# Ordering the GpSimd constant fills, and filling the bf16 row buffers through a 4-byte view, in a pipelined cross-attention and FFN kernel in raw Bass

A Trainium2 kernel in raw Bass, reviewed for correctness before it was run.

## The reference

~~~python
import numpy as np
import jax
import jax.numpy as jnp
def _softmax(x, axis=-1):
    return jax.nn.softmax(x, axis=axis)
def _gelu(x):
    return jax.nn.gelu(x, approximate=True)
def _silu(x):
    return jax.nn.silu(x)
def _sigmoid(x):
    return jax.nn.sigmoid(x)
def _layernorm(x, axis=-1, eps=1e-05):
    m = jnp.mean(x, axis=axis, keepdims=True)
    v = jnp.var(x, axis=axis, keepdims=True)
    return (x - m) / jnp.sqrt(v + eps)
def _scatter_add(tgt, idx, src, axis=0):
    return tgt.at[idx].add(src)
def _segment_sum(src, seg, n):
    return jax.ops.segment_sum(src, seg, n)
kernel_name = 'mk_xattn_ffn_d1_seqx_r4_735e3a'
def setup_inputs(seed: int=0):
    np.random.seed(seed)
    _w = jnp.asarray
    def _rec_inputs():
        import jax
        import jax.numpy as jnp
        _rk = jax.random.key(seed)
        x = 0.0002417 + 0.9998 * jax.random.normal(jax.random.fold_in(_rk, 1), (64, 128, 256), jnp.float32)
        _lenS = 128 - jax.random.randint(jax.random.fold_in(_rk, 7), (64,), 0, max(1, 128 // 4) + 1, jnp.int32)
        _lenS2 = 128 - jax.random.randint(jax.random.fold_in(_rk, 8), (64,), 0, max(1, 128 // 4) + 1, jnp.int32)
        _ctx_1024P = jax.random.normal(jax.random.fold_in(_rk, 11), (64, 16, 256), jnp.float32)
        _ctx_1024c = jax.random.dirichlet(jax.random.fold_in(_rk, 511), 0.3 * jnp.ones((16,), jnp.float32), (64, 128))
        _ctx_1024t = jnp.einsum('bsk,bkd->bsd', _ctx_1024c, _ctx_1024P)
        _ctx_1024t = _ctx_1024t * jax.lax.rsqrt(jnp.mean(jnp.square(_ctx_1024t)) + 1e-12) * 0.953939
        ctx_1024 = 7.22013e-05 + 1.00017 * (_ctx_1024t + 0.3 * jax.random.normal(jax.random.fold_in(_rk, 611), (64, 128, 256), jnp.float32))
        _validS = jnp.arange(128)[None, :] < _lenS[:, None]
        _validS2 = jnp.arange(128)[None, :] < _lenS2[:, None]
        _causal = jnp.tril(jnp.ones((128, 128), dtype=bool))
        mask_Bx1x1xS2_if1 = jnp.where(jnp.ones((64, 1, 1, 128), dtype=bool), 1, 0).astype(jnp.int32)
        return (x, ctx_1024, mask_Bx1x1xS2_if1)
    x, ctx_1024, mask_Bx1x1xS2_if1 = _rec_inputs()
    def _L0_xattn_setup():
        import jax, jax.numpy as jnp
        import numpy as np
        EMBED = 256
        HEADS = 16
        HEAD_DIM = EMBED // HEADS
        key = jax.random.key(seed)
        ks = jax.random.split(key, 12)
        N, L, E = (4, 512, EMBED)
        s = 1.0 / np.sqrt(E)
        return {'values': jax.random.normal(ks[0], (N, L, E), jnp.float32), 'keys': jax.random.normal(ks[1], (N, L, E), jnp.float32), 'query': jax.random.normal(ks[2], (N, L, E), jnp.float32), 'mask': jnp.ones((N, 1, 1, L), jnp.int32), 'Wv': jax.random.normal(ks[3], (E, E), jnp.float32) * s, 'bv': jnp.zeros((E,), jnp.float32), 'Wk': jax.random.normal(ks[4], (E, E), jnp.float32) * s, 'bk': jnp.zeros((E,), jnp.float32), 'Wq': jax.random.normal(ks[5], (E, E), jnp.float32) * s, 'bq': jnp.zeros((E,), jnp.float32), 'Wo': jax.random.normal(ks[6], (E, E), jnp.float32) * s, 'bo': jnp.zeros((E,), jnp.float32)}
    _L0_xattn_all = _L0_xattn_setup()
    _L0_xattn_in = {k: v for k, v in _L0_xattn_all.items() if k in ('Wv', 'bv', 'Wk', 'bk', 'Wq', 'bq', 'Wo', 'bo')}
    del _L0_xattn_all
    def _L0_ffn_setup():
        import jax, jax.numpy as jnp
        import numpy as np
        HIDDEN = 256
        INTER = 1024
        key = jax.random.key(seed)
        k1, k2, k3, k4, k5 = jax.random.split(key, 5)
        hidden_states = jax.random.normal(k1, (4, 512, HIDDEN), dtype=jnp.float32)
        W1 = jax.random.normal(k2, (HIDDEN, INTER), dtype=jnp.float32) * (1.0 / np.sqrt(HIDDEN))
        b1 = jax.random.normal(k3, (INTER,), dtype=jnp.float32) * 0.02
        W2 = jax.random.normal(k4, (INTER, HIDDEN), dtype=jnp.float32) * (1.0 / np.sqrt(INTER))
        b2 = jax.random.normal(k5, (HIDDEN,), dtype=jnp.float32) * 0.02
        return {'hidden_states': hidden_states, 'W1': W1, 'b1': b1, 'W2': W2, 'b2': b2}
    _L0_ffn_all = _L0_ffn_setup()
    _L0_ffn_in = {k: v for k, v in _L0_ffn_all.items() if k in ('W1', 'b1', 'W2', 'b2')}
    del _L0_ffn_all
    return {'x': x, 'ctx_1024': ctx_1024, 'mask_Bx1x1xS2_if1': mask_Bx1x1xS2_if1, 'L0_xattn_Wv': _L0_xattn_in['Wv'], 'L0_xattn_bv': _L0_xattn_in['bv'], 'L0_xattn_Wk': _L0_xattn_in['Wk'], 'L0_xattn_bk': _L0_xattn_in['bk'], 'L0_xattn_Wq': _L0_xattn_in['Wq'], 'L0_xattn_bq': _L0_xattn_in['bq'], 'L0_xattn_Wo': _L0_xattn_in['Wo'], 'L0_xattn_bo': _L0_xattn_in['bo'], 'L0_ffn_W1': _L0_ffn_in['W1'], 'L0_ffn_b1': _L0_ffn_in['b1'], 'L0_ffn_W2': _L0_ffn_in['W2'], 'L0_ffn_b2': _L0_ffn_in['b2']}
def reference(x, ctx_1024, mask_Bx1x1xS2_if1, L0_xattn_Wv, L0_xattn_bv, L0_xattn_Wk, L0_xattn_bk, L0_xattn_Wq, L0_xattn_bq, L0_xattn_Wo, L0_xattn_bo, L0_ffn_W1, L0_ffn_b1, L0_ffn_W2, L0_ffn_b2):
    import jax
    import jax.numpy as jnp
    def _L0_xattn_ref(values, keys, query, mask, Wv, bv, Wk, bk, Wq, bq, Wo, bo):
        import jax, jax.numpy as jnp
        import numpy as np
        EMBED = 256
        HEADS = 16
        HEAD_DIM = EMBED // HEADS
        N, L, E = values.shape
        H, D = (HEADS, HEAD_DIM)
        v = (values @ Wv + bv).reshape(N, L, H, D)
        k = (keys @ Wk + bk).reshape(N, L, H, D)
        q = (query @ Wq + bq).reshape(N, L, H, D)
        energy = jnp.einsum('nqhd,nkhd->nhqk', q, k)
        energy = jnp.where(mask == 0, jnp.float32(-1e+20), energy)
        attn = jax.nn.softmax(energy / np.sqrt(D), axis=3)
        out = jnp.einsum('nhqk,nkhd->nqhd', attn, v).reshape(N, L, E)
        return out @ Wo + bo
    def _L0_ffn_ref(hidden_states, W1, b1, W2, b2):
        import jax, jax.numpy as jnp
        import numpy as np
        HIDDEN = 256
        INTER = 1024
        h = jax.nn.relu(jnp.einsum('bsh,hi->bsi', hidden_states, W1) + b1)
        return jnp.einsum('bsi,ih->bsh', h, W2) + b2
    x = x + _L0_xattn_ref(ctx_1024, ctx_1024, _layernorm(x, axis=-1), mask_Bx1x1xS2_if1, L0_xattn_Wv, L0_xattn_bv, L0_xattn_Wk, L0_xattn_bk, L0_xattn_Wq, L0_xattn_bq, L0_xattn_Wo, L0_xattn_bo)
    x = x + _L0_ffn_ref(_layernorm(x, axis=-1), L0_ffn_W1, L0_ffn_b1, L0_ffn_W2, L0_ffn_b2)
    return x
_drawn_inputs = setup_inputs
def setup_inputs(seed=0):
    import zlib
    import numpy as np
    out = dict(_drawn_inputs(seed))
    spreads = {'L0_xattn_bv': (0.0, 0.1),
     'L0_xattn_bk': (0.0, 0.8),
     'L0_xattn_bq': (0.0, 0.377),
     'L0_xattn_bo': (0.0, 0.1)}
    factors = {'L0_ffn_b1': 5.457, 'L0_ffn_b2': 3.912}
    for name, (base, spread) in spreads.items():
        noise = np.random.default_rng([zlib.crc32(name.encode()), seed]).standard_normal(out[name].shape)
        drawn = base * np.exp(spread * noise) if base else spread * noise
        out[name] = jnp.asarray(drawn.astype(out[name].dtype))
    for name, factor in factors.items():
        out[name] = (out[name] * factor).astype(out[name].dtype)
    return out
~~~

## The kernel before

This version failed with a data race:

~~~text
RaceCondition: Serialization hazard (Pool instruction with Q7 core 6 writing SBUF partitions 96-111 then Pool instruction with Q7 core 0 writing SBUF partitions 96-111): the earlier instruction is Pool instruction #10 and engine Pool is only synchronized with Pool instructions through #6 when the current instruction issues; two Q7 cores both reading, or both writing, the same 16 SBUF partitions at the same time can corrupt data and hang the Pool engine (seen on trn2 hardware). Make the Pool engine wait for the earlier instruction's completion before it issues the current one.
Earlier instruction:
I-427 :  PL Memset out=[dt.float32@minus_half_set:[[2, 128], [1, 2]]] mode=Const constant=3204448256  update:S[consts_set]++1
Current instruction:
I-428 :  PL Memset out=[dt.bfloat16@q_rows0_set+393216:[[4096, 32], [1, 4096]]] mode=Const constant=16256  update:S[consts_set]++1
~~~

~~~python
import numpy as np
import concourse.bass as bass
from concourse import mybir
from contextlib import ExitStack
B, S, E, HEADS, F = 64, 128, 256, 16, 1024
D = E // HEADS
P = 128
GB = 2
T = GB * S
GROUPS = B // GB
KT = E // P
FT = F // P
HH = P // D
QUADS = HEADS // 4
EPS = 1e-5
MASKED = float(np.float32(-1e20))
SCORE_SCALE = 1.0 / float(np.sqrt(D))
PAIRS = ((0, 0), (0, 1), (1, 0), (0, 2), (1, 1), (2, 0))
ROWS_PRODUCTS = len(PAIRS) * D
ROWS_MASK = ROWS_PRODUCTS + 3
ROWS_MAX = ROWS_MASK + 3
def stage_lags():
    return {"N": 0, "A": 1, "B": 2, "C": 3, "F": 4}
LAG = stage_lags()
class Step:
    def __init__(self, pair, k, in_loop):
        self.pair, self.k, self.in_loop = pair, k, in_loop
    def has(self, stage):
        return self.in_loop or 0 <= self.k - LAG[stage] < GROUPS
    def before(self):
        return Step(self.pair, self.k - 1, self.in_loop)
    def parity(self, stage):
        return (self.k - LAG[stage]) % 2
    def group(self, stage):
        return self.pair * 2 + (self.k - LAG[stage])
    def count(self, stage, per, done):
        return self.pair * (2 * per) + (per * (self.k - LAG[stage]) + done)
    def count_alternate(self, stage, per, done):
        return self.pair * per + (per * ((self.k - LAG[stage]) // 2) + done)
def split3(value):
    parts, rest = [], np.float32(value)
    for _ in range(3):
        bits = np.array(rest, np.float32).view(np.uint32).astype(np.uint64)
        bits = ((bits + 0x7FFF + ((bits >> 16) & 1)) & 0xFFFF0000).astype(np.uint32)
        part = bits.view(np.float32)
        parts.append(float(part))
        rest = np.float32(rest - part)
    return parts
def build(nc, x, ctx_t, mask, wq, wk, wv, wo, w1, w2, bq, bk, bv, bo, b1, b2, out):
    fp32, f32r, bf16, i32 = mybir.dt.float32, mybir.dt.float32r, mybir.dt.bfloat16, mybir.dt.int32
    ALU, ACT, AX = mybir.AluOpType, mybir.ActivationFunctionType, mybir.AxisListType
    x_g = x.rearrange("(g j) p e -> g p j e", j=GB)
    out_g = out.rearrange("(g j) p e -> g p j e", j=GB)
    mask_g = mask.rearrange("(g j) a b k -> g (a b) (j k)", j=GB)
    ctx = ExitStack()
    with ctx:
        def sb(name, shape, dt=fp32):
            return ctx.enter_context(nc.sbuf_tensor(name, shape, dt))
        def sem(name):
            return ctx.enter_context(nc.semaphore(name))
        w_cols = {"wq": KT * E, "wk": KT * E, "wv": KT * E, "wo": KT * E, "w1": KT * F, "w2": FT * E}
        w_raw = sb("w_raw", [P, sum(w_cols.values())])
        w_hi = {n: sb(f"{n}_hi", [P, c], f32r) for n, c in w_cols.items()}
        w_lo = {n: sb(f"{n}_lo", [P, c], f32r) for n, c in w_cols.items()}
        bq_col, bk_col, b1_col = sb("bq_col", [P, KT]), sb("bk_col", [P, KT]), sb("b1_col", [P, FT])
        bv_row, bo_row, b2_row = sb("bv_row", [P, 1, E]), sb("bo_row", [P, 1, E]), sb("b2_row", [P, 1, E])
        ident = sb("ident", [P, P])
        ident_bf = sb("ident_bf", [P, P], bf16)
        minus_half = sb("minus_half", [P, GB])
        x_in = [sb(f"x_in{i}", [P, GB, E]) for i in range(2)]
        n_stats, n_mv = sb("n_stats", [P, GB, 6]), sb("n_mv", [P, GB, 2])
        n_var, n_rstd = sb("n_var", [P, GB]), sb("n_rstd", [P, GB])
        xn = sb("xn", [P, GB, E])
        ctx_in = [sb(f"ctx_in{i}", [P, KT, T]) for i in range(2)]
        mask_in = [sb(f"mask_in{i}", [P, T], i32) for i in range(2)]
        keep = sb("keep", [P, T])
        mask_parts = sb("mask_parts", [1, 3, T], bf16)
        ctx_hi, ctx_lo = sb("ctx_hi", [P, KT, T], f32r), sb("ctx_lo", [P, KT, T], f32r)
        xnT_hi, xnT_lo = sb("xnT_hi", [P, KT, T], f32r), sb("xnT_lo", [P, KT, T], f32r)
        q_rest, k_rest = sb("q_rest", [P, KT, T]), sb("k_rest", [P, KT, T])
        q_parts, k_parts = sb("q_parts", [P, 3, KT, T], bf16), sb("k_parts", [P, 3, KT, T], bf16)
        q_rows = [sb(f"q_rows{i}", [P, HEADS, T], bf16) for i in range(2)]
        k_rows = [sb(f"k_rows{i}", [P, HEADS, T], bf16) for i in range(2)]
        v_ones = [sb(f"v_ones{i}", [P, GB, HEADS, 2 * D]) for i in range(2)]
        minus_max, max_rest = sb("minus_max", [P, HEADS]), sb("max_rest", [P, HEADS])
        max_parts = sb("max_parts", [P, 3, HEADS], bf16)
        max_rows = sb("max_rows", [3 * HEADS, S], bf16)
        probs = sb("probs", [P, HEADS, S])
        attn_raw = sb("attn_raw", [P, QUADS, T])
        numer, denom = sb("numer", [P, KT, T]), sb("denom", [P, KT, T])
        attn_hi, attn_lo = sb("attn_hi", [P, KT, T], f32r), sb("attn_lo", [P, KT, T], f32r)
        x_res, x2, x2_bias = sb("x_res", [P, GB, E]), sb("x2", [P, GB, E]), sb("x2_bias", [P, GB, E])
        c_stats, c_mv = sb("c_stats", [P, GB, 6]), sb("c_mv", [P, GB, 2])
        c_var, c_rstd = sb("c_var", [P, GB]), sb("c_rstd", [P, GB])
        x2n = sb("x2n", [P, GB, E])
        x2T_hi, x2T_lo = sb("x2T_hi", [P, KT, T], f32r), sb("x2T_lo", [P, KT, T], f32r)
        hid = [sb(f"hid{i}", [P, 2, T]) for i in range(2)]
        hid_hi, hid_lo = sb("hid_hi", [P, FT, T], f32r), sb("hid_lo", [P, FT, T], f32r)
        scores = [ctx.enter_context(nc.psum_tensor(f"scores{i}", [P, HEADS // 2, S], fp32)) for i in range(2)]
        attn_ps = ctx.enter_context(nc.psum_tensor("attn_ps", [P, QUADS, S], fp32))
        bank = {n: ctx.enter_context(nc.psum_tensor(f"bank_{n}", [P, 2, T], fp32)) for n in "ABC"}
        max_ps = attn_ps[:, :, :].rearrange("p a b -> p (a b)").bitcast(bf16)[0:3 * HEADS, 0:S]
        w_loaded, consts_loaded, w_split_hi, w_split = sem("w_loaded"), sem("consts_loaded"), sem("w_split_hi"), sem("w_split")
        ident_zeroed, consts_set = sem("ident_zeroed"), sem("consts_set")
        x_loaded, ctx_loaded = [sem("x_loaded0"), sem("x_loaded1")], [sem("ctx_loaded0"), sem("ctx_loaded1")]
        mask_loaded = [sem("mask_loaded0"), sem("mask_loaded1")]
        res_loaded, out_stored = sem("res_loaded"), sem("out_stored")
        n_bn, n_ag, n_var_done, n_pow = sem("n_bn"), sem("n_ag"), sem("n_var_done"), sem("n_pow")
        xn_done, xnT_mm, xnT_hi_done, xnT_lo_done = sem("xn_done"), sem("xnT_mm"), sem("xnT_hi_done"), sem("xnT_lo_done")
        keep_done, mask_parts_done = sem("keep_done"), sem("mask_parts_done")
        ctx_hi_done, ctx_lo_done = sem("ctx_hi_done"), sem("ctx_lo_done")
        q_mm, k_mm, v_mm = sem("q_mm"), sem("k_mm"), sem("v_mm")
        q_out, k_out, q_hi_done, k_hi_done = sem("q_out"), sem("k_out"), sem("q_hi_done"), sem("k_hi_done")
        q_split, k_split, v_done = sem("q_split"), sem("k_split"), sem("v_done")
        q_rows_in, k_rows_in = [sem("q_rows_in0"), sem("q_rows_in1")], [sem("k_rows_in0"), sem("k_rows_in1")]
        scores_mm, max_done, max_split, maxT_mm, max_rows_done = sem("scores_mm"), sem("max_done"), sem("max_split"), sem("maxT_mm"), sem("max_rows_done")
        max_rows_in, shifted_mm, probs_done, attn_mm, attn_out = sem("max_rows_in"), sem("shifted_mm"), sem("probs_done"), sem("attn_mm"), sem("attn_out")
        packed = sem("packed")
        recip_done, attn_norm, attn_split, o_mm = sem("recip_done"), sem("attn_norm"), sem("attn_split"), sem("o_mm")
        res_bias, x2_done, x2_bias_done = sem("res_bias"), sem("x2_done"), sem("x2_bias_done")
        c_bn, c_ag, c_var_done, c_pow = sem("c_bn"), sem("c_ag"), sem("c_var_done"), sem("c_pow")
        x2n_done, x2T_mm, x2T_hi_done, x2T_lo_done = sem("x2n_done"), sem("x2T_mm"), sem("x2T_hi_done"), sem("x2T_lo_done")
        hid_mm, hid_out, hid_hi_done, hid_lo_done = sem("hid_mm"), sem("hid_out"), sem("hid_hi_done"), sem("hid_lo_done")
        f_mm, y_done = sem("f_mm"), sem("y_done")
        act_passed, sp_passed, pool_passed, dve_passed, pe_passed = sem("act_passed"), sem("sp_passed"), sem("pool_passed"), sem("dve_passed"), sem("pe_passed")
        def alone(eng, passed, semaphore, value):
            if isinstance(value, int):
                if value > 0:
                    eng.wait_ge(semaphore, value)
            else:
                eng.wait_ge(semaphore, value)
                eng.sem_inc(passed, 1)
        FILLS = [("xnT", "A", "C", xnT_lo_done, 1), ("q", "A", "B", q_out, 1), ("f", "F", "A", y_done, 1),
                 ("k", "A", "C", k_out, 1), ("o", "C", "B", x2_done, 1), ("v", "A", "C", v_done, 1),
                 ("x2T", "C", "A", x2T_lo_done, 1), ("h0", "C", "B", hid_out, 4), ("h1", "C", "C", hid_out, 4),
                 ("h2", "C", "A", hid_out, 4), ("h3", "C", "B", hid_out, 4)]
        def bank_free(eng, st, name):
            names = [f[0] for f in FILLS]
            me = FILLS[names.index(name)]
            here = [(st, f) for f in FILLS[:names.index(name)] if f[2] == me[2] and st.has(f[1])]
            prev, back = st, []
            while not here and not back:
                prev = prev.before()
                if not prev.in_loop and prev.k < 0:
                    return
                back = [(prev, f) for f in FILLS if f[2] == me[2] and prev.has(f[1])]
            at, f = (here or back)[-1]
            done = 1 if f[4] == 1 else int(f[0][1:]) + 1
            eng.wait_ge(f[3], at.count(f[1], f[4], done))
        def over_steps(eng, run_step):
            full = LAG["F"]
            for k in range(full):
                run_step(Step(0, k, False))
            with eng.Fori(0, (GROUPS - full) // 2) as pair:
                run_step(Step(pair, full, True))
                run_step(Step(pair, full + 1, True))
            for k in range(GROUPS, GROUPS + full):
                run_step(Step(0, k, False))
        block = ctx.enter_context(nc.Block())
        @block.sync
        def _(sp):
            def load_group(st):
                group, par = st.group("N"), st.parity("N")
                if st.in_loop or st.k > 1:
                    alone(sp, sp_passed, xn_done, st.count("A", GB, 0))
                    alone(sp, sp_passed, ctx_lo_done, st.count("A", 1, 0))
                    alone(sp, sp_passed, keep_done, st.count("A", 1, 0))
                    alone(sp, sp_passed, mask_parts_done, st.count("A", 1, 0))
                sp.dma_start(x_in[par][:, :, :], x_g[group]).then_inc(x_loaded[par], 16)
                sp.dma_start(ctx_in[par][:, :, :], ctx_t[group]).then_inc(ctx_loaded[par], 16)
                sp.dma_start(mask_in[par][:, :], mask_g[group].to_broadcast((P, T))).then_inc(mask_loaded[par], 16)
            load_group(Step(0, 0, False))
            c0 = 0
            for n, w in (("wq", wq), ("wk", wk), ("wv", wv), ("wo", wo), ("w1", w1), ("w2", w2)):
                sp.dma_start(w_raw[:, c0:c0 + w_cols[n]], w).then_inc(w_loaded, 16)
                c0 += w_cols[n]
            for t, v in ((bq_col, bq), (bk_col, bk), (b1_col, b1)):
                sp.dma_start(t[:, :], v).then_inc(consts_loaded, 16)
            for t, v in ((bv_row, bv), (bo_row, bo), (b2_row, b2)):
                sp.dma_start(t[:, 0, :], v.to_broadcast((P, E))).then_inc(consts_loaded, 16)
            def run_step(st):
                if st.has("N") and (st.in_loop or st.k > 0):
                    load_group(st)
                if st.has("C"):
                    if st.in_loop or st.k > LAG["C"]:
                        alone(sp, sp_passed, x2_done, st.count("C", 1, 0))
                    sp.dma_start(x_res[:, :, :], x_g[st.group("C")]).then_inc(res_loaded, 16)
                if st.has("A"):
                    par = st.parity("A")
                    if st.in_loop or st.k > LAG["A"] + 1:
                        alone(sp, sp_passed, shifted_mm, st.count("B", 2 * GB, 0))
                    alone(sp, sp_passed, mask_parts_done, st.count("A", 1, 1))
                    for r in range(3):
                        sp.dma_start(k_rows[par][ROWS_PRODUCTS + r:ROWS_PRODUCTS + r + 1, :, :],
                                     mask_parts[0:1, r:r + 1, :].to_broadcast((1, HEADS, T))).then_inc(k_rows_in[par], 16)
                def max_rows_to_queries(j):
                    par = st.parity("B")
                    alone(sp, sp_passed, max_rows_done, st.count("B", GB, j + 1))
                    sp.dma_start(q_rows[par][ROWS_MASK:ROWS_MAX, :, j * S:(j + 1) * S],
                                 max_rows[:, :]).then_inc(max_rows_in, 16)
                if st.has("B"):
                    max_rows_to_queries(0)
                if st.has("A"):
                    par = st.parity("A")
                    alone(sp, sp_passed, q_split, st.count("A", 3, 3))
                    for n, (qp, _) in enumerate(PAIRS):
                        sp.dma_start(q_rows[par][n * D:(n + 1) * D, :, :].rearrange("d h t -> d (h t)"),
                                     q_parts[:, qp, :, :].rearrange("p a t -> p (a t)")).then_inc(q_rows_in[par], 16)
                if st.has("B"):
                    max_rows_to_queries(1)
                if st.has("F"):
                    alone(sp, sp_passed, y_done, st.count("F", 1, 1))
                    sp.dma_start(out_g[st.group("F")], x2_bias[:, :, :]).then_inc(out_stored, 16)
                if st.has("A"):
                    alone(sp, sp_passed, k_split, st.count("A", 3, 3))
                    for n, (_, kp) in enumerate(PAIRS):
                        sp.dma_start(k_rows[par][n * D:(n + 1) * D, :, :].rearrange("d h t -> d (h t)"),
                                     k_parts[:, kp, :, :].rearrange("p a t -> p (a t)")).then_inc(k_rows_in[par], 16)
                if st.has("B"):
                    alone(sp, sp_passed, attn_out, st.count("B", GB, GB))
                    if st.has("C"):
                        alone(sp, sp_passed, attn_split, st.count("C", 2, 2))
                    for r in range(4):
                        for half, dst in ((0, numer), (1, denom)):
                            p0 = 32 * r + D * half
                            sp.dma_start(dst[64 * (r % 2):64 * (r % 2) + 64, r // 2, :],
                                         attn_raw[p0:p0 + D, :, :]).then_inc(packed, 16)
            over_steps(sp, run_step)
            sp.wait_ge(out_stored, 16 * GROUPS)
        @block.gpsimd
        def _(pool):
            for t in (ident, ident_bf):
                nc.gpsimd.memset(t[:, :], 0.0).then_inc(ident_zeroed, 1)
            pool.wait_ge(ident_zeroed, 2)
            for t in (ident, ident_bf):
                nc.gpsimd.affine_select(out=t[:, :], in_=t[:, :], compare_op=ALU.not_equal, fill=1.0, base=0,
                                        pattern=[[-1, P]], channel_multiplier=1).then_inc(consts_set, 1)
            nc.gpsimd.memset(minus_half[:, :], -0.5).then_inc(consts_set, 1)
            for i in range(2):
                nc.gpsimd.memset(q_rows[i][96:128, :, :], 1.0).then_inc(consts_set, 1)
                nc.gpsimd.memset(k_rows[i][96:128, :, :], 1.0).then_inc(consts_set, 1)
                nc.gpsimd.memset(v_ones[i][:, :, :, :], 1.0).then_inc(consts_set, 1)
            pool.wait_ge(consts_set, 9)
            def split_parts(done, out_sem, value, parts, rest, out_count):
                pass
            def run_step(st):
                if st.has("C"):
                    alone(pool, pool_passed, res_loaded, st.count("C", 16, 16))
                    if st.k == LAG["C"]:
                        pool.wait_ge(consts_loaded, 6 * 16)
                    nc.gpsimd.tensor_tensor(x_res[:, :, :], x_res[:, :, :], bo_row[:, :, :].to_broadcast((P, GB, E)),
                                            ALU.add).then_inc(res_bias, 1)
                if st.has("N"):
                    alone(pool, pool_passed, n_var_done, st.count("N", 1, 1))
                    nc.gpsimd.tensor_tensor(n_rstd[:, :], n_var[:, :], minus_half[:, :], ALU.pow).then_inc(n_pow, 1)
                if st.has("A"):
                    par = st.parity("A")
                    alone(pool, pool_passed, ctx_loaded[par], st.count_alternate("A", 16, 16))
                    alone(pool, pool_passed, v_mm, st.count("A", 1, 0))
                    nc.gpsimd.tensor_scalar(ctx_hi[:, :, :], ctx_in[par][:, :, :], 1.0, 1.0, ALU.mult,
                                            ALU.mult).then_inc(ctx_hi_done, 1)
                    alone(pool, pool_passed, ctx_hi_done, st.count("A", 1, 1))
                    nc.gpsimd.tensor_tensor(ctx_lo[:, :, :], ctx_in[par][:, :, :], ctx_hi[:, :, :].bitcast(fp32),
                                            ALU.subtract).then_inc(ctx_lo_done, 1)
                if st.has("C"):
                    alone(pool, pool_passed, recip_done, st.count("C", 1, 1))
                    nc.gpsimd.tensor_tensor(numer[:, :, :], numer[:, :, :], denom[:, :, :], ALU.mult).then_inc(attn_norm, 1)
                    alone(pool, pool_passed, attn_norm, st.count("C", 1, 1))
                    alone(pool, pool_passed, o_mm, st.count("C", 1, 0))
                    nc.gpsimd.tensor_scalar(attn_hi[:, :, :], numer[:, :, :], 1.0, 1.0, ALU.mult,
                                            ALU.mult).then_inc(attn_split, 1)
                    alone(pool, pool_passed, attn_split, st.count("C", 2, 1))
                    nc.gpsimd.tensor_tensor(attn_lo[:, :, :], numer[:, :, :], attn_hi[:, :, :].bitcast(fp32),
                                            ALU.subtract).then_inc(attn_split, 1)
                if st.has("A"):
                    for hi_done, done, parts, rest, rows_in in ((q_hi_done, q_split, q_parts, q_rest, q_rows_in),
                                                                (k_hi_done, k_split, k_parts, k_rest, k_rows_in)):
                        alone(pool, pool_passed, hi_done, st.count("A", 1, 1))
                        nc.gpsimd.tensor_tensor(rest[:, :, :], rest[:, :, :], parts[:, 0, :, :],
                                                ALU.subtract).then_inc(done, 1)
                        alone(pool, pool_passed, done, st.count("A", 3, 1))
                        nc.gpsimd.tensor_scalar(parts[:, 1, :, :], rest[:, :, :], 1.0, 1.0, ALU.mult,
                                                ALU.mult).then_inc(done, 1)
                        alone(pool, pool_passed, done, st.count("A", 3, 2))
                        nc.gpsimd.tensor_tensor(parts[:, 2, :, :], rest[:, :, :], parts[:, 1, :, :],
                                                ALU.subtract).then_inc(done, 1)
                if st.has("C"):
                    alone(pool, pool_passed, c_var_done, st.count("C", 1, 1))
                    nc.gpsimd.tensor_tensor(c_rstd[:, :], c_var[:, :], minus_half[:, :], ALU.pow).then_inc(c_pow, 1)
                    if st.in_loop or st.k > LAG["C"]:
                        alone(pool, pool_passed, out_stored, st.count("C", 16, 0))
                    nc.gpsimd.tensor_tensor(x2_bias[:, :, :], x2[:, :, :], b2_row[:, :, :].to_broadcast((P, GB, E)),
                                            ALU.add).then_inc(x2_bias_done, 1)
            over_steps(pool, run_step)
        @block.scalar
        def _(act):
            def run_step(st):
                def transposed_hi(stage, mm, bank_name, hi, done, used, used_count):
                    alone(act, act_passed, mm, st.count(stage, 1, 1))
                    alone(act, act_passed, used, used_count)
                    nc.scalar.activation(hi[:, :, :], bank[bank_name][:, :, :], ACT.Copy).then_inc(done, 1)
                def exps(j):
                    for half in range(2):
                        alone(act, act_passed, shifted_mm, st.count("B", 2 * GB, 2 * j + half + 1))
                        alone(act, act_passed, attn_mm, st.count("B", GB, j))
                        nc.scalar.activation(probs[:, half * 8:half * 8 + 8, :], scores[half][:, :, :], ACT.Exp,
                                             scale=SCORE_SCALE).then_inc(probs_done, 1)
                def attn_evac(j):
                    alone(act, act_passed, attn_mm, st.count("B", GB, j + 1))
                    if j == 0:
                        alone(act, act_passed, packed, st.count("B", 128, 0))
                    nc.scalar.activation(attn_raw[:, :, j * S:(j + 1) * S], attn_ps[:, :, :], ACT.Copy).then_inc(attn_out, 1)
                def hidden(i):
                    alone(act, act_passed, hid_mm, st.count("C", 4, i + 1))
                    alone(act, act_passed, hid_lo_done, st.count("C", 4, i - 1))
                    for u in range(2):
                        f = 2 * i + u
                        ins = nc.scalar.activation(hid[i % 2][:, u, :], bank["BCAB"[i]][:, u, :], ACT.Relu,
                                                   bias=b1_col[:, f:f + 1])
                    ins.then_inc(hid_out, 1)
                    alone(act, act_passed, hid_out, st.count("C", 4, i + 1))
                    alone(act, act_passed, f_mm, st.count("C", 1, 0))
                    nc.scalar.activation(hid_hi[:, 2 * i:2 * i + 2, :], hid[i % 2][:, :, :], ACT.Copy).then_inc(hid_hi_done, 1)
                if st.has("A"):
                    transposed_hi("A", xnT_mm, "C", xnT_hi, xnT_hi_done, q_mm, st.count("A", 1, 0))
                    if st.k == LAG["A"]:
                        act.wait_ge(consts_loaded, 6 * 16)
                    alone(act, act_passed, q_mm, st.count("A", 1, 1))
                    alone(act, act_passed, q_split, st.count("A", 3, 0))
                    for t in range(KT):
                        ins = nc.scalar.activation(q_rest[:, t, :], bank["B"][:, t, :], ACT.Identity, bias=bq_col[:, t:t + 1])
                    ins.then_inc(q_out, 1)
                    alone(act, act_passed, q_out, st.count("A", 1, 1))
                    if st.in_loop or st.k > LAG["A"]:
                        last = st.before()
                        alone(act, act_passed, q_rows_in[last.parity("A")], last.count_alternate("A", 96, 96))
                    nc.scalar.activation(q_parts[:, 0, :, :], q_rest[:, :, :], ACT.Copy).then_inc(q_hi_done, 1)
                    alone(act, act_passed, k_out, st.count("A", 1, 1))
                    if st.in_loop or st.k > LAG["A"]:
                        last = st.before()
                        alone(act, act_passed, k_rows_in[last.parity("A")], last.count_alternate("A", 144, 144))
                    nc.scalar.activation(k_parts[:, 0, :, :], k_rest[:, :, :], ACT.Copy).then_inc(k_hi_done, 1)
                if st.has("B"):
                    exps(0)
                    attn_evac(0)
                if st.has("C"):
                    transposed_hi("C", x2T_mm, "A", x2T_hi, x2T_hi_done, hid_mm, st.count("C", 4, 0))
                    hidden(0)
                if st.has("B"):
                    exps(1)
                if st.has("C"):
                    hidden(1)
                if st.has("B"):
                    attn_evac(1)
                if st.has("C"):
                    hidden(2)
                    hidden(3)
            over_steps(act, run_step)
        @block.vector
        def _(dve):
            def split_weights(names, n_done):
                for n in names:
                    c0 = sum(list(w_cols.values())[:list(w_cols).index(n)])
                    raw = w_raw[:, c0:c0 + w_cols[n]]
                    dve.wait_ge(w_loaded, 6 * 16)
                    nc.vector.tensor_copy(w_hi[n][:, :], raw).then_inc(w_split_hi, 1)
                    n_done += 1
                    dve.wait_ge(w_split_hi, n_done)
                    nc.vector.tensor_tensor(w_lo[n][:, :], raw, w_hi[n][:, :].bitcast(fp32), ALU.subtract).then_inc(w_split, 1)
            def run_step(st):
                def statistics(stage, src, stats, mv, var, bn, ag, var_done):
                    for j in range(GB):
                        nc.vector.bn_stats(stats[:, j, :], src[:, j, :]).then_inc(bn, 1)
                    for j in range(GB):
                        alone(dve, dve_passed, bn, st.count(stage, GB, GB))
                        nc.vector.bn_aggr(mv[:, j, :], stats[:, j, :]).then_inc(ag, 1)
                    dve.wait_ge(ag, st.count(stage, GB, GB))
                    nc.vector.tensor_scalar_add(var[:, :], mv[:, :, 1], EPS).then_inc(var_done, 1)
                def normalise(stage, src, mv, rstd, pow_done, dst, done):
                    alone(dve, dve_passed, pow_done, st.count(stage, 1, 1))
                    for j in range(GB):
                        nc.vector.tensor_scalar(dst[:, j, :], src[:, j, :], mv[:, j, 0:1], rstd[:, j:j + 1],
                                                ALU.subtract, ALU.mult).then_inc(done, 1)
                def maxima(j):
                    for half in range(2):
                        alone(dve, dve_passed, scores_mm, st.count("B", 2 * GB, 2 * j + half + 1))
                        nc.vector.tensor_reduce(minus_max[:, half * 8:half * 8 + 8], scores[half][:, :, :], axis=AX.X,
                                                op=ALU.max, negate=True).then_inc(max_done, 1)
                    alone(dve, dve_passed, max_done, st.count("B", 2 * GB, 2 * j + 2))
                    alone(dve, dve_passed, maxT_mm, st.count("B", GB, j))
                    nc.vector.tensor_copy(max_parts[:, 0, :], minus_max[:, :]).then_inc(max_split, 1)
                    dve.wait_ge(max_split, st.count("B", 4 * GB, 4 * j + 1))
                    nc.vector.tensor_tensor(max_rest[:, :], minus_max[:, :], max_parts[:, 0, :], ALU.subtract).then_inc(max_split, 1)
                    dve.wait_ge(max_split, st.count("B", 4 * GB, 4 * j + 2))
                    nc.vector.tensor_copy(max_parts[:, 1, :], max_rest[:, :]).then_inc(max_split, 1)
                    dve.wait_ge(max_split, st.count("B", 4 * GB, 4 * j + 3))
                    nc.vector.tensor_tensor(max_parts[:, 2, :], max_rest[:, :], max_parts[:, 1, :], ALU.subtract).then_inc(max_split, 1)
                    dve.wait_ge(maxT_mm, st.count("B", GB, j + 1))
                    alone(dve, dve_passed, max_rows_in, st.count("B", 16 * GB, 16 * j))
                    nc.vector.tensor_copy(max_rows[:, :], max_ps).then_inc(max_rows_done, 1)
                def transposed_lo(stage, bank_name, hi, lo, hi_done, done):
                    alone(dve, dve_passed, hi_done, st.count(stage, 1, 1))
                    nc.vector.tensor_tensor(lo[:, :, :], bank[bank_name][:, :, :], hi[:, :, :].bitcast(fp32),
                                            ALU.subtract).then_inc(done, 1)
                def hidden_lo(i):
                    alone(dve, dve_passed, hid_hi_done, st.count("C", 4, i + 1))
                    nc.vector.tensor_tensor(hid_lo[:, 2 * i:2 * i + 2, :], hid[i % 2][:, :, :],
                                            hid_hi[:, 2 * i:2 * i + 2, :].bitcast(fp32), ALU.subtract).then_inc(hid_lo_done, 1)
                if st.has("A"):
                    transposed_lo("A", "C", xnT_hi, xnT_lo, xnT_hi_done, xnT_lo_done)
                    par = st.parity("A")
                    alone(dve, dve_passed, mask_loaded[par], st.count_alternate("A", 16, 16))
                    nc.vector.tensor_scalar(keep[:, :], mask_in[par][:, :], 0.0, None, ALU.not_equal).then_inc(keep_done, 1)
                    if st.in_loop or st.k > LAG["A"]:
                        last = st.before()
                        alone(dve, dve_passed, k_rows_in[last.parity("A")], last.count_alternate("A", 144, 144))
                    for r, part in enumerate(split3(MASKED)):
                        ins = nc.vector.tensor_scalar(mask_parts[:, r, :], mask_in[par][0:1, :], 0.0, part,
                                                      ALU.is_equal, ALU.mult)
                    ins.then_inc(mask_parts_done, 1)
                if st.has("B"):
                    maxima(0)
                if st.has("A"):
                    alone(dve, dve_passed, k_mm, st.count("A", 1, 1))
                    alone(dve, dve_passed, keep_done, st.count("A", 1, 1))
                    alone(dve, dve_passed, k_split, st.count("A", 3, 0))
                    if st.k == LAG["A"]:
                        dve.wait_ge(consts_loaded, 6 * 16)
                    for t in range(KT):
                        ins = nc.vector.scalar_tensor_tensor(out=k_rest[:, t, :], in0=bank["C"][:, t, :],
                                                             scalar=bk_col[:, t:t + 1], in1=keep[:, :],
                                                             op0=ALU.add, op1=ALU.mult)
                    ins.then_inc(k_out, 1)
                if st.has("C"):
                    alone(dve, dve_passed, packed, st.count("C", 128, 128))
                    nc.vector.reciprocal(denom[:, :, :], denom[:, :, :]).then_inc(recip_done, 1)
                if st.has("A"):
                    alone(dve, dve_passed, v_mm, st.count("A", 1, 1))
                    for j in range(GB):
                        ins = nc.vector.tensor_tensor(
                            v_ones[par][:, j, :, 0:D], bank["C"][:, j, :].rearrange("p (h d) -> p h d", d=D),
                            bv_row[:, 0, :].rearrange("p (h d) -> p h d", d=D), ALU.add)
                    ins.then_inc(v_done, 1)
                if st.has("C"):
                    alone(dve, dve_passed, o_mm, st.count("C", 1, 1))
                    alone(dve, dve_passed, res_bias, st.count("C", 1, 1))
                    alone(dve, dve_passed, x2_bias_done, st.count("C", 1, 0))
                    nc.vector.tensor_tensor(x2[:, :, :], bank["B"][:, :, :], x_res[:, :, :], ALU.add).then_inc(x2_done, 1)
                    alone(dve, dve_passed, x2_done, st.count("C", 1, 1))
                    statistics("C", x2, c_stats, c_mv, c_var, c_bn, c_ag, c_var_done)
                if st.has("B"):
                    maxima(1)
                if st.has("C"):
                    alone(dve, dve_passed, x2T_mm, st.count("C", 1, 0))
                    normalise("C", x2, c_mv, c_rstd, c_pow, x2n, x2n_done)
                if st.has("F"):
                    alone(dve, dve_passed, f_mm, st.count("F", 1, 1))
                    alone(dve, dve_passed, x2_bias_done, st.count("F", 1, 1))
                    nc.vector.tensor_tensor(x2_bias[:, :, :], bank["A"][:, :, :], x2_bias[:, :, :], ALU.add).then_inc(y_done, 1)
                if st.has("C"):
                    transposed_lo("C", "A", x2T_hi, x2T_lo, x2T_hi_done, x2T_lo_done)
                    for i in range(4):
                        hidden_lo(i)
                if st.has("N"):
                    par = st.parity("N")
                    alone(dve, dve_passed, x_loaded[par], st.count_alternate("N", 16, 16))
                    statistics("N", x_in[par], n_stats, n_mv, n_var, n_bn, n_ag, n_var_done)
                    alone(dve, dve_passed, xnT_mm, st.count("N", 1, 0))
                    normalise("N", x_in[par], n_mv, n_rstd, n_pow, xn, xn_done)
                if not st.in_loop and st.k == 0:
                    split_weights(("wq", "wk", "wv"), 0)
                if not st.in_loop and st.k == 1:
                    split_weights(("wo", "w1", "w2"), 3)
            over_steps(dve, run_step)
        @block.tensor
        def _(pe):
            w = {n: (w_hi[n][:, :].rearrange("p (k m) -> p k m", k=KT if n != "w2" else FT),
                     w_lo[n][:, :].rearrange("p (k m) -> p k m", k=KT if n != "w2" else FT)) for n in w_cols}
            def three_passes(out_ap, lhs, rhs, steps, first=True, last=True):
                runs = [(a, b, k) for k in steps for a, b in ((1, 0), (0, 1), (0, 0))]
                for n, (a, b, k) in enumerate(runs):
                    ins = nc.tensor.matmul(out_ap, lhs(a, k), rhs(b, k), start=first and n == 0,
                                           stop=last and n == len(runs) - 1)
                return ins
            def run_step(st):
                def score_rows(j, rows, done, slot_free):
                    par = st.parity("B")
                    for half in range(2):
                        slot_free(half)
                        for i in range(8):
                            h = half * 8 + i
                            ks = k_rows[par][0:rows, h, j * S:(j + 1) * S]
                            qs = q_rows[par][0:rows, h, j * S:(j + 1) * S]
                            a, b = (qs, ks) if rows == ROWS_MASK else (ks, qs)
                            ins = nc.tensor.matmul(scores[half][:, i, :], a, b, start=True, stop=True)
                        ins.then_inc(done, 1)
                def plain_scores(j):
                    if j == 0:
                        par = st.parity("B")
                        pe.wait_ge(q_rows_in[par], st.count_alternate("B", 96, 96))
                        pe.wait_ge(k_rows_in[par], st.count_alternate("B", 144, 144))
                        if st.k == LAG["B"]:
                            pe.wait_ge(consts_set, 9)
                    def slot_free(half):
                        if st.in_loop or st.k > LAG["B"] or j > 0:
                            pe.wait_ge(probs_done, st.count("B", 2 * GB, 2 * j - 1 + half))
                    score_rows(j, ROWS_MASK, scores_mm, slot_free)
                def max_transpose(j):
                    alone(pe, pe_passed, max_split, st.count("B", 4 * GB, 4 * j + 4))
                    alone(pe, pe_passed, attn_out, st.count("B", GB, j))
                    nc.tensor.transpose(max_ps, max_parts[:, :, :].rearrange("p a h -> p (a h)"),
                                        ident_bf[:, :]).then_inc(maxT_mm, 1)
                def shifted_scores(j):
                    pe.wait_ge(max_rows_in, st.count("B", 16 * GB, 16 * (j + 1)))
                    def slot_free(half):
                        pe.wait_ge(max_done, st.count("B", 2 * GB, 2 * j + half + 1))
                    score_rows(j, ROWS_MAX, shifted_mm, slot_free)
                def attend(j):
                    par = st.parity("B")
                    pe.wait_ge(probs_done, st.count("B", 2 * GB, 2 * j + 2))
                    pe.wait_ge(v_done, st.count("B", 1, 1))
                    for quad in range(QUADS):
                        for r in range(4):
                            h = 4 * quad + r
                            ins = nc.tensor.matmul(attn_ps[32 * r:32 * r + 32, quad, :], v_ones[par][:, j, h, :],
                                                   probs[:, h, :], start=True, stop=True)
                    ins.then_inc(attn_mm, 1)
                def transposes(stage, name, bank_name, src, src_done, mm):
                    bank_free(pe, st, name)
                    pe.wait_ge(src_done, st.count(stage, GB, GB))
                    for t in range(KT):
                        for j in range(GB):
                            ins = nc.tensor.transpose(bank[bank_name][:, t, j * S:(j + 1) * S],
                                                      src[:, j, t * P:(t + 1) * P], ident[:, :])
                    ins.then_inc(mm, 1)
                def project(name, w_name, hi, lo, mm):
                    bank_free(pe, st, name)
                    for t in range(KT):
                        ins = three_passes(bank["B" if name == "q" else "C"][:, t, :],
                                           lambda a, k: w[w_name][a][:, k, t * P:(t + 1) * P],
                                           lambda b, k: (hi, lo)[b][:, k, :], range(KT))
                    ins.then_inc(mm, 1)
                def rows_out(name, bank_name, pair, w_name, mm):
                    bank_free(pe, st, name)
                    for j in range(GB):
                        ins = three_passes(bank[bank_name][:, j, :],
                                           lambda a, k: pair[a][:, k, j * S:(j + 1) * S],
                                           lambda b, k: w[w_name][b][:, k, :], range(KT))
                    ins.then_inc(mm, 1)
                def second_product(j, half):
                    steps = range(half * FT // 2, (half + 1) * FT // 2)
                    if j == 0 and half == 0:
                        bank_free(pe, st, "f")
                        pe.wait_ge(hid_lo_done, st.count("F", 4, 4))
                    ins = three_passes(bank["A"][:, j, :], lambda a, k: (hid_hi, hid_lo)[a][:, k, j * S:(j + 1) * S],
                                       lambda b, k: w["w2"][b][:, k, :], steps, half == 0, half == 1)
                    if j == GB - 1 and half == 1:
                        ins.then_inc(f_mm, 1)
                def first_product(i):
                    bank_free(pe, st, f"h{i}")
                    for u in range(2):
                        f = 2 * i + u
                        ins = three_passes(bank["BCAB"[i]][:, u, :], lambda a, k: w["w1"][a][:, k, f * P:(f + 1) * P],
                                           lambda b, k: (x2T_hi, x2T_lo)[b][:, k, :], range(KT))
                    ins.then_inc(hid_mm, 1)
                a, b, c, f = st.has("A"), st.has("B"), st.has("C"), st.has("F")
                if b:
                    plain_scores(0)
                if a:
                    if st.k == LAG["A"]:
                        pe.wait_ge(w_split, 3)
                        pe.wait_ge(consts_set, 9)
                    transposes("A", "xnT", "C", xn, xn_done, xnT_mm)
                if f:
                    second_product(0, 0)
                if a:
                    pe.wait_ge(xnT_lo_done, st.count("A", 1, 1))
                    project("q", "wq", xnT_hi, xnT_lo, q_mm)
                if b:
                    max_transpose(0)
                if f:
                    second_product(0, 1)
                if a:
                    pe.wait_ge(ctx_lo_done, st.count("A", 1, 1))
                    project("k", "wk", ctx_hi, ctx_lo, k_mm)
                if b:
                    shifted_scores(0)
                if f:
                    second_product(1, 0)
                if b:
                    attend(0)
                    plain_scores(1)
                if a:
                    rows_out("v", "C", (ctx_hi, ctx_lo), "wv", v_mm)
                if c:
                    if st.k == LAG["C"]:
                        pe.wait_ge(w_split, 6)
                    pe.wait_ge(attn_split, st.count("C", 2, 2))
                    rows_out("o", "B", (attn_hi, attn_lo), "wo", o_mm)
                if b:
                    max_transpose(1)
                if f:
                    second_product(1, 1)
                if c:
                    transposes("C", "x2T", "A", x2n, x2n_done, x2T_mm)
                    pe.wait_ge(x2T_lo_done, st.count("C", 1, 1))
                    first_product(0)
                if b:
                    shifted_scores(1)
                if c:
                    first_product(1)
                    first_product(2)
                if b:
                    attend(1)
                if c:
                    first_product(3)
            over_steps(pe, run_step)
_INS = ["x", "ctx_t", "mask", "wq", "wk", "wv", "wo", "w1", "w2", "bq", "bk", "bv", "bo", "b1", "b2"]
def kernel(**inputs):
    import concourse.bacc as bacc
    from concourse.bass_utils import run_bass_kernel_spmd
    n = {k.replace("L0_xattn_", "").replace("L0_ffn_", ""): np.asarray(v) for k, v in inputs.items()}
    def tiles(w):
        return w.reshape(w.shape[0] // P, P, w.shape[1]).transpose(1, 0, 2).reshape(P, -1)
    def by_dim(w):
        return w.reshape(w.shape[0], HH, KT, D).transpose(0, 2, 3, 1).reshape(w.shape[0], E)
    wo = n["Wo"].reshape(QUADS, KT, 2, D, E).transpose(1, 2, 3, 0, 4).reshape(E, E)
    arrays = {
        "x": n["x"],
        "ctx_t": n["ctx_1024"].reshape(GROUPS, GB, S, KT, P).transpose(0, 4, 3, 1, 2).reshape(GROUPS, P, KT, T),
        "mask": n["mask_Bx1x1xS2_if1"],
        "wq": tiles(by_dim(n["Wq"])), "wk": tiles(by_dim(n["Wk"])), "wv": tiles(n["Wv"]), "wo": tiles(wo),
        "w1": tiles(n["W1"]), "w2": tiles(n["W2"]),
        "bq": by_dim(n["bq"][None]).reshape(KT, P).T, "bk": by_dim(n["bk"][None]).reshape(KT, P).T,
        "bv": n["bv"][None], "bo": n["bo"][None], "b1": n["b1"].reshape(FT, P).T, "b2": n["b2"][None],
    }
    arrays = {k: np.ascontiguousarray(v) for k, v in arrays.items()}
    nc = bacc.Bacc("TRN2", target_bir_lowering=False, num_devices=1)
    args = [nc.dram_tensor(f"in_{k}", arrays[k].shape, mybir.dt.from_np(arrays[k].dtype), kind="ExternalInput").ap()
            for k in _INS]
    out = nc.dram_tensor("out", (B, S, E), mybir.dt.float32, kind="ExternalOutput").ap()
    build(nc, *args, out)
    r = run_bass_kernel_spmd(nc, [{f"in_{k}": arrays[k] for k in _INS}], core_ids=[0])
    return r.results[0]["out"]
~~~

## The change

The change makes the Pool engine wait for each constant fill to complete before it issues the next, so fills that cover different partition ranges never have two Q7 cores writing the same sixteen partitions. The fills are gathered in a list and chained through `consts_set`, whose final count stays at 9 for the consumers on the tensor engine. The bf16 row buffers are filled through an fp32 view with the bit pattern 0x3F803F80, two bf16 ones per word, which halves the elements each fill writes. An unused helper is removed.

~~~diff
--- before.py
+++ after.py
@@ -234,16 +234,17 @@
             pool.wait_ge(ident_zeroed, 2)
             for t in (ident, ident_bf):
                 nc.gpsimd.affine_select(out=t[:, :], in_=t[:, :], compare_op=ALU.not_equal, fill=1.0, base=0,
                                         pattern=[[-1, P]], channel_multiplier=1).then_inc(consts_set, 1)
-            nc.gpsimd.memset(minus_half[:, :], -0.5).then_inc(consts_set, 1)
+            pair_of_ones = float(np.array([0x3F803F80], np.uint32).view(np.float32)[0])
+            fills = [(minus_half[:, :], -0.5)]
             for i in range(2):
-                nc.gpsimd.memset(q_rows[i][96:128, :, :], 1.0).then_inc(consts_set, 1)
-                nc.gpsimd.memset(k_rows[i][96:128, :, :], 1.0).then_inc(consts_set, 1)
-                nc.gpsimd.memset(v_ones[i][:, :, :, :], 1.0).then_inc(consts_set, 1)
+                fills += [(q_rows[i][96:128, :, :].bitcast(fp32), pair_of_ones),
+                          (k_rows[i][96:128, :, :].bitcast(fp32), pair_of_ones), (v_ones[i][:, :, :, :], 1.0)]
+            for done, (dst, value) in enumerate(fills):
+                pool.wait_ge(consts_set, 2 + done)
+                nc.gpsimd.memset(dst, value).then_inc(consts_set, 1)
             pool.wait_ge(consts_set, 9)
-            def split_parts(done, out_sem, value, parts, rest, out_count):
-                pass
             def run_step(st):
                 if st.has("C"):
                     alone(pool, pool_passed, res_loaded, st.count("C", 16, 16))
                     if st.k == LAG["C"]:
~~~

## The check

The check is the build for the chip, then a run in the instruction-level simulator with its race detector on. The run must end, and the outputs must be finite and agree with the reference within bounds. The ways it can end:

A. it passes
B. a data race: two accesses to the same memory (SBUF, PSUM or DRAM) that nothing orders, a PSUM bank conflict among them
C. a semaphore race: a wait that different increments can meet, or an increment or clear that is not ordered with a wait and can change what the wait sees
D. deadlock or hang: instructions wait on each other for ever, whether the build finds the cycle, the simulator stops, or the run times out
E. NaN or inf turns up in an output or on the way
F. wrong values: finite, but they differ from the reference by more than the check allows
G. a read of memory that was never written or still holds another tile's data, or an access out of bounds
H. the build refuses the kernel: no space, an operand or instruction that the hardware rules do not allow, or a check of the builder such as low-precision accumulation
I. the chip stops the program with an error

## The review, before the run

**The changed lines.** Two `affine_select` instructions bring `consts_set` to 2. `fills` has seven entries, and `pool.wait_ge(consts_set, 2 + done)` waits for 2 through 8. The last fill brings the count to 9, which `pool.wait_ge(consts_set, 9)` and PE both expect. Only Pool increments this semaphore, and every wait asks for the whole count so far, so no other increment can meet it. The reported hazard (`minus_half` on 128 partitions, then `q_rows[0][96:128]`) is closed, and so are the later pairs.

**The 4-byte view.** `q_rows[i][96:128, :, :].bitcast(fp32)` turns [32, 16, 256] bf16 into [32, 16, 128] fp32. The row is 8192 bytes, so the view is aligned. 0x3F803F80 is a finite fp32 value of about 1.0019 and needs no rounding, so each half reads back as bf16 1.0.

**Memset against later DMA.** SP writes `k_rows[par][96:99]` after `mask_parts_done`. That follows `xnT_hi_done`, then `xnT_mm`, which PE issues after `pe.wait_ge(consts_set, 9)`. This is ordered. `v_ones` is ordered through `v_mm` in the same way.

**Space.** SBUF comes to about 206 KB per partition, under roughly 208 KiB. PSUM is 4 + 1 + 3 = 8 banks.

**Buffers and banks.** Loads into `x_in`, `ctx_in` and `mask_in` wait for the group two earlier. `k_rows` and `q_rows` wait for `shifted_mm` of the group two earlier. `bank_free` gives the right last reader for banks A, B and C in the prologue, loop and epilogue. DMA semaphores are waited at full multiples. These are safe.

**Layouts.** `by_dim` puts head 2*(p%8)+a and dim p//8 on partition p, which matches the flattened row DMAs. The `wo` permutation matches the packing of `numer`.

**Cross-engine order inside one step.** This deserves the least trust. Take k = 1, the first step with both N (group 1) and A (group 0).

- Pool's `run_step` does N before A. It waits `alone(pool, pool_passed, n_var_done, st.count("N", 1, 1))`, which is 1*(1-0)+1 = 2. Only after that does it reach the block that writes `ctx_hi` and `ctx_lo` and increments `ctx_lo_done`.
- DVE increments `n_var_done` once per N. The first comes in step 0. The second is in `statistics("N", ...)`, near the end of step 1's program. Before it, DVE must pass `alone(dve, dve_passed, k_mm, st.count("A", 1, 1))`, which is `k_mm` ≥ 1.
- PE increments `k_mm` in `project("k", ...)`, directly behind `pe.wait_ge(ctx_lo_done, st.count("A", 1, 1))`, which is `ctx_lo_done` ≥ 1.
- `ctx_lo_done` has one producer, the Pool subtraction in the A block. Step 0 has no A, so the count is still 0.

Pool therefore waits for DVE, DVE for PE, and PE for Pool. Each engine runs its stream in program order, and nothing else raises these three semaphores. The waits are plain integers in the unrolled prologue, so loop registers play no part.

ACT then stops at `k_out` and SP at `q_split`. The same order repeats in every step that has both stages.

**What runs before that point.** Step 0 completes: `n_var_done` 1, `n_pow`, `xn_done`, and the first weight splits. In step 1 the xnT transposes, `xnT_hi`, `xnT_lo`, the mask parts and the q projection all run with ordered accesses. No race or uninitialised read appears there. The old hazard sat in the Pool preamble, ahead of this cycle, so the previous failure says nothing about whether the steps can finish.

**Numerics.** Three-part bf16 scores and hi/lo float32r products look adequate, but the run does not get that far.

Chances: A 3%, B 3%, C 1%, D 90%, E 0.5%, F 1%, G 0.5%, H 1%, I 0%.

Forecast: D

## The result

The version deadlocked.

~~~text
DeadlockException: Deadlock detected!
simulate(): machine quiescent with 16 timeline(s) still parked — deadlock:
  core 0 I-1262: parked on SemWait { wait: SyncWait { sync_type: semaphore, id: 127, ant_name: Some("k_mm"), wait_mode: sem_ge_imm, wait_value: Some(1), wait_reg: None }, receive_overhead_ns: 11 }
  core 0 I-2023: parked on SemWait { wait: SyncWait { sync_type: semaphore, id: 125, ant_name: Some("ctx_lo_done"), wait_mode: sem_ge_imm, wait_value: Some(1), wait_reg: None }, receive_overhead_ns: 12 }
  core 0 I-445: parked on SemWait { wait: SyncWait { sync_type: semaphore, id: 116, ant_name: Some("n_var_done"), wait_mode: sem_ge_imm, wait_value: Some(2), wait_reg: None }, receive_overhead_ns: 35 }
  core 0 I-447: parked on DeviceAcquire { device: Engine { engine: Pool, component: WAIT_STAGE }, role: OTHER, parts: DeviceParts { mask: 65535, mode: 0 } }
  core 0 I-449: parked on DeviceAcquire { device: Engine { engine: Pool, component: WAIT_STAGE }, role: OTHER, parts: DeviceParts { mask: 65535, mode: 0 } }
  core 0 I-451: parked on DeviceAcquire { device: Engine { engine: Pool, component: WAIT_STAGE }, role: OTHER, parts: DeviceParts { mask: 65535, mode: 0 } }
  core 0 I-453: parked on DeviceAcquire { device: Engine { engine: Pool, component: WAIT_STAGE }, role: OTHER, parts: DeviceParts { mask: 65535, mode: 0 } }
  core 0 I-455: parked on DeviceAcquire { device: Engine { engine: Pool, component: WAIT_STAGE }, role: OTHER, parts: DeviceParts { mask: 65535, mode: 0 } }
  core 0 I-457: parked on DeviceAcquire { device: Engine { engine: Pool, component: WAIT_STAGE }, role: OTHER, parts: DeviceParts { mask: 65535, mode: 0 } }
  core 0 I-459: parked on DeviceAcquire { device: Engine { engine: Pool, component: WAIT_STAGE }, role: OTHER, parts: DeviceParts { mask: 65535, mode: 0 } }
  core 0 I-461: parked on DeviceAcquire { device: Engine { engine: Pool, component: WAIT_STAGE }, role: OTHER, parts: DeviceParts { mask: 65535, mode: 0 } }
  core 0 I-728: parked on SemWait { wait: SyncWait { sync_type: semaphore, id: 130, ant_name: Some("k_out"), wait_mode: sem_ge_imm, wait_value: Some(1), wait_reg: None }, receive_overhead_ns: 8 }
  core 0 I-730: parked on DeviceAcquire { device: Engine { engine: Activation, component: WAIT_STAGE }, role: OTHER, parts: DeviceParts { mask: 65535, mode: 0 } }
  core 0 I-75: parked on SemWait { wait: SyncWait { sync_type: semaphore, id: 133, ant_name: Some("q_split"), wait_mode: sem_ge_imm, wait_value: Some(3), wait_reg: None }, receive_overhead_ns: 0 }
  Core 0: DVE waits for PE, PE waits for PL, PL waits for DVE.
[cut]
~~~

## The repair

A later version passed the same check. Against the failing version:

~~~diff
--- before.py
+++ after.py
@@ -251,9 +251,6 @@
                         pool.wait_ge(consts_loaded, 6 * 16)
                     nc.gpsimd.tensor_tensor(x_res[:, :, :], x_res[:, :, :], bo_row[:, :, :].to_broadcast((P, GB, E)),
                                             ALU.add).then_inc(res_bias, 1)
-                if st.has("N"):
-                    alone(pool, pool_passed, n_var_done, st.count("N", 1, 1))
-                    nc.gpsimd.tensor_tensor(n_rstd[:, :], n_var[:, :], minus_half[:, :], ALU.pow).then_inc(n_pow, 1)
                 if st.has("A"):
                     par = st.parity("A")
                     alone(pool, pool_passed, ctx_loaded[par], st.count_alternate("A", 16, 16))
@@ -292,6 +289,9 @@
                         alone(pool, pool_passed, out_stored, st.count("C", 16, 0))
                     nc.gpsimd.tensor_tensor(x2_bias[:, :, :], x2[:, :, :], b2_row[:, :, :].to_broadcast((P, GB, E)),
                                             ALU.add).then_inc(x2_bias_done, 1)
+                if st.has("N"):
+                    alone(pool, pool_passed, n_var_done, st.count("N", 1, 1))
+                    nc.gpsimd.tensor_tensor(n_rstd[:, :], n_var[:, :], minus_half[:, :], ALU.pow).then_inc(n_pow, 1)
             over_steps(pool, run_step)
         @block.scalar
         def _(act):
~~~

## Which parts matter

Each of these was run through the same check:

- only the part of the repair at lines 254 to 256 (from `if st.has("N"):`) of the failing version: deadlocked, as before
- only the part of the repair at lines 295 to 295 (from `over_steps(pool, run_step)`) of the failing version: failed with a data race ("RaceCondition: Single-core race (core 0) / WRITE(n_rstd) without proper synchronization with prior op WRITE(n_rstd) which is Pool instruction #17, but this WRITE is only synchronized with Pool instructions through #16. / Prior Instruction I-443 :  PL TensorTensor wait:S[n_var_done]>=1 out=[dt.float32@n_rstd_set:[[2, 128], [1, 2]]] in=[dt.float32@n_var_set:[[2, 128], [1, 2]], dt.float32@minus_half_set:[[2, 128], [1, 2]]] op=AluOpType.pow  update:S[n_pow]++1")

## Why

The fault is the place of the N block in Pool's `run_step`. It stands before the A block, while DVE does its N work at the end of the same step. The first step that has both stages is k = 1, in the unrolled prologue: N for group 1 and A for group 0.

The code order in that step on each of the three engines:

- **Pool.** The N block waits `alone(pool, pool_passed, n_var_done, st.count("N", 1, 1))`, that is 1*(1-0)+1 = 2. Below it, the A block writes `ctx_hi` and `ctx_lo` and raises `ctx_lo_done`.
- **DVE.** The A work waits `alone(dve, dve_passed, k_mm, st.count("A", 1, 1))`, that is 1. Below it, near the end of the step, `statistics("N", ...)` raises `n_var_done` for the second time. Step 0 raised it once.
- **PE.** It waits `pe.wait_ge(ctx_lo_done, st.count("A", 1, 1))`, that is 1. The next line, `project("k", "wk", ctx_hi, ctx_lo, k_mm)`, raises `k_mm`.

In each stream the wait stands above the increment that another engine needs. Step 0 has no A, so `ctx_lo_done` and `k_mm` are still 0. Pool waits for DVE, DVE for PE and PE for Pool.

The tool shows the same cycle. I-445 is parked on `n_var_done` for 2, I-1262 on `k_mm` for 1 and I-2023 on `ctx_lo_done` for 1. The part shown ends with "DVE waits for PE, PE waits for PL, PL waits for DVE."

The other parked waits are consequences. ACT stands at `k_out` for 1, which DVE raises below its `k_mm` wait. SP stands at `q_split` for 3, which Pool raises below its N block. The entries parked on Pool's `WAIT_STAGE` are queued behind I-445.

The reviewed diff did not create this. The N block stood in the same place in the version before, which stopped earlier, on its constant fills. The `fills` chain removed that race, because this run got past it. It plays no part in the cycle.

The repair moves the three N lines to the end of Pool's `run_step`. In step 1 Pool then raises `ctx_lo_done` and finishes the splits without needing the new statistics. DVE reaches its own N, and Pool meets that at the end. This cures the cycle, and the version passed.

The move is one change in two halves, and the runs show that neither half is enough:

- **Deletion only** deadlocked. By the code, nothing then raises `n_pow`, and `normalise("N", ...)` waits for 1 already in step 0. That run's message is not shown, so this cause is read from the code.
- **Insertion only** left two `n_rstd` writes in each step that has N. I-443 carries the wait `n_var_done` >= 1, which is step 0's value. The second write had its wait already met and nothing ordered it after the first, so the race detector stopped the run. That run says nothing about the cycle in step 1.

A smaller shift, to just below the `ctx_lo` line, would break this cycle but leave another where N meets C. Pool would wait for DVE's N before raising `attn_split`. DVE's `o_mm` wait, above its N work, needs PE's `rows_out("o", ...)`, which waits on `attn_split`. This is read from the code and not run.

## On a chip

It would hang on a chip as well: each engine runs its own instruction stream and synchronises only through semaphores, so three waits whose increments each stand below another of the waits are never met. This rests on the code and on the Trainium skill's pages "Trainium Architecture — The Big Picture" and "Debugging Trainium Hangs", which lists an unsatisfiable set of semaphore waits as a cause of kernel hangs; no chip run is shown.

## The review in hindsight

The review forecast D and named the cycle that the simulator reported, with the same three semaphores and the same values 2, 1 and 1.

The deciding step was to look past the changed preamble and lay the streams side by side in one step: "Take k = 1, the first step with both N (group 1) and A (group 0)." For each wait it then asked where its increment stands in the producer's own program order. It also noted that step 0 has no A, so nothing could have raised `ctx_lo_done` beforehand.

Its secondary predictions held too: ACT stopped at `k_out` and SP at `q_split`. The remark that "the previous failure says nothing about whether the steps can finish" kept the cured race from counting as evidence of health. The run shows no flaw in the argument. The buffer, space and numerics points it called safe fit the later version that passed.

## What to carry to other kernels

When a version stopped early, everything behind that stop is untested by that run, so a fix there calls for a check of the whole program order and not only of the changed lines. In a software-pipelined kernel with hand-written waits, take the first step in which two stages coincide and write each engine's waits and increments in code order. If one engine does a stage first and its partner does that stage last, follow what the partner needs in between. When moving an instruction with its wait, remove it from the old place and add it at the new one together: here one half alone deadlocked and the other half alone raced.
